# Output phase: cosine product scaled on ScalarE, GCN rows added by an accumulating DMA, means moved to ScalarE, stage timing shifted

A Trainium2 kernel in raw Bass, reviewed for correctness before it was run.

## The reference

~~~python
import numpy as np
import jax
import jax.numpy as jnp
def _softmax(x, axis=-1):
    return jax.nn.softmax(x, axis=axis)
def _gelu(x):
    return jax.nn.gelu(x, approximate=True)
def _silu(x):
    return jax.nn.silu(x)
def _sigmoid(x):
    return jax.nn.sigmoid(x)
def _layernorm(x, axis=-1, eps=1e-05):
    m = jnp.mean(x, axis=axis, keepdims=True)
    v = jnp.var(x, axis=axis, keepdims=True)
    return (x - m) / jnp.sqrt(v + eps)
def _scatter_add(tgt, idx, src, axis=0):
    return tgt.at[idx].add(src)
def _segment_sum(src, seg, n):
    return jax.ops.segment_sum(src, seg, n)
kernel_name = 'mk_gnn_resnorm_d1_gnn_r8_f0331b'
def setup_inputs(seed: int=0):
    np.random.seed(seed)
    _w = jnp.asarray
    def _rec_inputs():
        import jax
        import jax.numpy as jnp
        _gk = jax.random.key(seed)
        x = -0.0002117 + 1 * jax.random.normal(jax.random.fold_in(_gk, 1), (6250, 512), jnp.float32)
        _s = jax.random.randint(jax.random.fold_in(_gk, 2), (50000,), 0, 6250, jnp.int32)
        _d = jax.random.randint(jax.random.fold_in(_gk, 3), (50000,), 0, 6250, jnp.int32)
        _loop = jnp.arange(6250, dtype=jnp.int32)
        src = jnp.concatenate([_s, _d, _loop])
        dst = jnp.concatenate([_d, _s, _loop])
        _o = jnp.argsort(dst, stable=True)
        src = src[_o]
        dst = dst[_o]
        return (x, src, dst)
    x, src, dst = _rec_inputs()
    def _L0_gnn_setup():
        import jax, jax.numpy as jnp
        import numpy as np
        N, D = (6250, 512)
        E = 50000
        P_POW, M_SCALE, EPS = (2, 2, 1e-10)
        def _layer_norm(x, gamma, beta, eps=1e-05):
            mu = jnp.mean(x, axis=-1, keepdims=True)
            var = jnp.mean(jnp.square(x - mu), axis=-1, keepdims=True)
            return (x - mu) * jax.lax.rsqrt(var + eps) * gamma + beta
        def _former(Q, V):
            Q = jax.nn.relu(_layer_norm(Q, 1.0, 0.0))
            H = jnp.sum(Q, axis=1, keepdims=True) ** P_POW
            m = (jnp.max(H) - jnp.min(H)) * M_SCALE
            H = jnp.pi / (2.0 * m) * H
            cosQ = Q * jnp.cos(H)
            sinQ = Q * jnp.sin(H)
            out = cosQ @ (cosQ.T @ V) + sinQ @ (sinQ.T @ V)
            norm = cosQ @ jnp.sum(cosQ, axis=0)[:, None] + sinQ @ jnp.sum(sinQ, axis=0)[:, None] + EPS
            return out / norm
        def _gcn(x, edge_index, Wg, bg):
            loop = jnp.arange(N, dtype=edge_index.dtype)
            src = jnp.concatenate([edge_index[0], loop])
            dst = jnp.concatenate([edge_index[1], loop])
            deg = jax.ops.segment_sum(jnp.ones_like(src, dtype=x.dtype), dst, num_segments=N)
            dinv = jax.lax.rsqrt(jnp.maximum(deg, 1e-12))
            coef = (dinv[src] * dinv[dst])[:, None]
            xw = x @ Wg
            return jax.ops.segment_sum(xw[src] * coef, dst, num_segments=N) + bg
        key = jax.random.key(seed)
        ks = jax.random.split(key, 10)
        s = 1.0 / np.sqrt(D)
        return {'x': jax.random.normal(ks[0], (N, D), dtype=jnp.float32), 'edge_index': jax.random.randint(ks[1], (2, E), 0, N, dtype=jnp.int64), 'Wq': jax.random.uniform(ks[2], (D, D), jnp.float32, -s, s), 'bq': jax.random.uniform(ks[3], (D,), jnp.float32, -s, s), 'Wv': jax.random.uniform(ks[4], (D, D), jnp.float32, -s, s), 'bv': jax.random.uniform(ks[5], (D,), jnp.float32, -s, s), 'Wg': jax.random.uniform(ks[6], (D, D), jnp.float32, -s, s), 'bg': jax.random.uniform(ks[7], (D,), jnp.float32, -s, s), 'gamma': jnp.ones((D,), jnp.float32), 'beta': jnp.zeros((D,), jnp.float32)}
    _L0_gnn_all = _L0_gnn_setup()
    _L0_gnn_in = {k: v for k, v in _L0_gnn_all.items() if k in ('Wq', 'bq', 'Wv', 'bv', 'Wg', 'bg', 'gamma', 'beta')}
    del _L0_gnn_all
    return {'x': x, 'src': src, 'dst': dst, 'L0_gnn_Wq': _L0_gnn_in['Wq'], 'L0_gnn_bq': _L0_gnn_in['bq'], 'L0_gnn_Wv': _L0_gnn_in['Wv'], 'L0_gnn_bv': _L0_gnn_in['bv'], 'L0_gnn_Wg': _L0_gnn_in['Wg'], 'L0_gnn_bg': _L0_gnn_in['bg'], 'L0_gnn_gamma': _L0_gnn_in['gamma'], 'L0_gnn_beta': _L0_gnn_in['beta']}
def reference(x, src, dst, L0_gnn_Wq, L0_gnn_bq, L0_gnn_Wv, L0_gnn_bv, L0_gnn_Wg, L0_gnn_bg, L0_gnn_gamma, L0_gnn_beta):
    import jax
    import jax.numpy as jnp
    def _L0_gnn_ref(x, edge_index, Wq, bq, Wv, bv, Wg, bg, gamma, beta):
        import jax, jax.numpy as jnp
        import numpy as np
        N, D = (6250, 512)
        E = 50000
        P_POW, M_SCALE, EPS = (2, 2, 1e-10)
        def _layer_norm(x, gamma, beta, eps=1e-05):
            mu = jnp.mean(x, axis=-1, keepdims=True)
            var = jnp.mean(jnp.square(x - mu), axis=-1, keepdims=True)
            return (x - mu) * jax.lax.rsqrt(var + eps) * gamma + beta
        def _former(Q, V):
            Q = jax.nn.relu(_layer_norm(Q, 1.0, 0.0))
            H = jnp.sum(Q, axis=1, keepdims=True) ** P_POW
            m = (jnp.max(H) - jnp.min(H)) * M_SCALE
            H = jnp.pi / (2.0 * m) * H
            cosQ = Q * jnp.cos(H)
            sinQ = Q * jnp.sin(H)
            out = cosQ @ (cosQ.T @ V) + sinQ @ (sinQ.T @ V)
            norm = cosQ @ jnp.sum(cosQ, axis=0)[:, None] + sinQ @ jnp.sum(sinQ, axis=0)[:, None] + EPS
            return out / norm
        def _gcn(x, edge_index, Wg, bg):
            loop = jnp.arange(N, dtype=edge_index.dtype)
            src = jnp.concatenate([edge_index[0], loop])
            dst = jnp.concatenate([edge_index[1], loop])
            deg = jax.ops.segment_sum(jnp.ones_like(src, dtype=x.dtype), dst, num_segments=N)
            dinv = jax.lax.rsqrt(jnp.maximum(deg, 1e-12))
            coef = (dinv[src] * dinv[dst])[:, None]
            xw = x @ Wg
            return jax.ops.segment_sum(xw[src] * coef, dst, num_segments=N) + bg
        Q = jax.nn.relu(x @ Wq + bq)
        V = x @ Wv + bv
        out = _former(Q, V) + _gcn(x, edge_index, Wg, bg) + V
        out = _layer_norm(out, gamma, beta)
        out = jax.nn.relu(out)
        return out
    edge_index = jnp.stack([src, dst])
    x = _layernorm(x + _L0_gnn_ref(x, edge_index, L0_gnn_Wq, L0_gnn_bq, L0_gnn_Wv, L0_gnn_bv, L0_gnn_Wg, L0_gnn_bg, L0_gnn_gamma, L0_gnn_beta), axis=-1)
    return x
_drawn_inputs = setup_inputs
def setup_inputs(seed=0):
    import zlib
    import numpy as np
    out = dict(_drawn_inputs(seed))
    spreads = {'L0_gnn_gamma': (1.0, 0.2), 'L0_gnn_beta': (0.0, 0.1)}
    factors = {}
    for name, (base, spread) in spreads.items():
        noise = np.random.default_rng([zlib.crc32(name.encode()), seed]).standard_normal(out[name].shape)
        drawn = base * np.exp(spread * noise) if base else spread * noise
        out[name] = jnp.asarray(drawn.astype(out[name].dtype))
    for name, factor in factors.items():
        out[name] = (out[name] * factor).astype(out[name].dtype)
    return out
~~~

## The kernel before

This version passed the check below.

Parts that the change does not touch are left out, as marked.

~~~python
from contextlib import ExitStack
import numpy as np
import concourse.bass as bass
from concourse import mybir
F32 = mybir.dt.float32
F32R = mybir.dt.float32r
BF16 = mybir.dt.bfloat16
I32 = mybir.dt.int32
U32 = mybir.dt.uint32
U16 = mybir.dt.uint16
ALU = mybir.AluOpType
ACT = mybir.ActivationFunctionType
AX = mybir.AxisListType
P = 128
LEAD = 18
BIG = 4096.0
PI = float(np.pi)
TURN_HI = 6.28125
TURN_MID = float(np.float32(2 * np.pi - 6.28125))
TURN_LO = float(2 * np.pi - 6.28125 - TURN_MID)
ROUND = 12582912.0
HALF_PI = float(np.float32(np.pi / 2))
# ... lines 23 to 26 left out
def build_layer(nc, x, src, dst, Wq, bq, Wv, bv, Wg, bg, gamma, beta, out):
    N, D = x.shape
    E = src.shape[0]
    B = D // P
    TILES = -(-N // P)
    FULL = N // P
    TAIL = N - FULL * P
    CHUNKS = -(-E // P)
    GROUPS = -(-CHUNKS // P)
    HIST = -(-CHUNKS // TILES)
    PER_TILE = 18
    RING = 9
    SPLIT = 3
    AHEAD = 12
    LAY_OUT = 11
    COLS = GROUPS * P
    LN_EPS = 1e-5
    NORM_EPS = 1e-10
    QV_STEPS, COS_STEPS, SIN_STEPS, OUT_STEPS = 3, 6, 6, 3
    QV_LOOPS, COS_LOOPS, SIN_LOOPS = FULL // 3, FULL // 6, FULL // 6
    OUT_LOOPS = FULL // 3
    COS_SEQ = QV_LOOPS + 1
    SIN_SEQ = COS_SEQ + COS_LOOPS
    OUT_SEQ = SIN_SEQ + SIN_LOOPS
    assert B == 4 and TAIL and FULL == 48 and OUT_SEQ + OUT_LOOPS == TILES
    assert HIST * TILES <= COLS and CHUNKS + PER_TILE <= COLS and PER_TILE % RING == 0
    table = nc.dram_tensor("scaled_g", [TILES * P, D], F32).ap()
    values = nc.dram_tensor("values", [TILES * P, D], F32).ap()
    combined = nc.dram_tensor("gcn_plus_values", [TILES * P, D], F32).ap()
    turned_x = nc.dram_tensor("turned_x", [TILES * P, 2 * D], F32).ap()
    ctx = ExitStack()
    with ctx:
        def sb(name, shape, dt):
            return ctx.enter_context(nc.sbuf_tensor(name, shape, dt))
        def sem(name):
            return ctx.enter_context(nc.semaphore(name))
        def bank(name):
            return ctx.enter_context(nc.psum_tensor(name, [P, D], F32))
# ... lines 65 to 126 left out
        HALF = (-(-HIST // 2), HIST // 2)
        mod_hot = [stage[:, 2:6, :].rearrange("p a d -> p (a d)")[:, h * HALF[0] * 64:(h + 1) * HALF[0] * 64]
                   .bitcast(BF16).rearrange("p (c j) -> p c j", j=P) for h in range(2)]
        DIVW = TILES + 1
# ... lines 131 to 143 left out
        def tile_of(ap, t, w=D):
            return ap[:, t * w:(t + 1) * w] if isinstance(t, int) else ap[:, bass.ds(t * w, w)]
        def dram_rows(ap, t, r):
            return ap[t * P:t * P + r, :] if isinstance(t, int) else ap[bass.ds(t * P, r), :]
        def column(ap, c):
            return ap[:, c:c + 1] if isinstance(c, int) else ap[:, bass.ds(c, 1)]
        s = {}
        for name in (
            "setup_done", "pads_set", "dst_loaded", "src_loaded", "bias_loaded", "g_x_turned",
            "g_scaled", "table_written", "own_added", "own_loaded", "combined_stored",
            "combine_loaded", "m_split", "v_kept", "q_biased", "rows_bias_loaded",
            "moment_split", "o_turned", "consts_set", "columns_ready", "chunk_indexed", "extra_indexed",
            "chunk_rounded", "chunk_summed", "extra_landed", "extra_summed", "raw_rounded",
            "g_summed", "g_x_hi", "g_kept", "degrees_kept", "root_taken", "extra_rounded",
            "gcn_combined", "q_summed", "q_rect", "q_stats", "q_root", "q_scaled",
            "q_kept", "angle_ready", "cos_sin_ready", "m_summed", "m_hi", "moment_ready",
            "moment_hi", "sums_kept", "sums_turned", "cs_rounded", "o_products", "o_hi", "o_norm_ready", "o_stats1", "o_squared1", "o_squared2",
            "o_final", "o_scaled2", "dve_chain", "edges_f", "ident_ready", "raw_split",
            "edges_turned", "edges_kept", "limits_ready", "limits_turned", "ranges_ready",
            "ranges_turned", "schedule_ready", "dst_staged", "bins_used", "bins_ready", "g_x_split",
            "degrees_summed", "dinv_ready", "chunk_hot", "chunk_split",
            "extra_split", "gcn_summed", "v_summed", "spread_step", "extremes_turned",
            "factor_spread", "cs_split", "o_split", "o_normed", "o_root1", "o_stats2",
            "o_root2", "variance_linked", "factors_linked", "norm_linked", "mix_linked",
            "affine_linked", "o_factors_linked", "g_raw_loaded", "q_raw_loaded", "v_raw_loaded",
        ):
            s[name] = sem(name)
        landed = [sem(f"row_landed{n}") for n in range(RING)]
        g_x_loaded = [sem(f"g_x_loaded{n}") for n in range(2)]
        x_loaded = [sem(f"x_loaded{n}") for n in range(3)]
        xt_stored = [sem(f"xt_stored{n}") for n in range(4)]
        v_stored = [sem(f"v_stored{n}") for n in range(3)]
        mv_loaded = [sem(f"mv_loaded{n}") for n in range(2)]
        ox_loaded = [sem(f"ox_loaded{n}") for n in range(2)]
        oc_loaded = [sem(f"oc_loaded{n}") for n in range(4)]
        o_stored = [sem(f"o_stored{n}") for n in range(4)]
        block = ctx.enter_context(nc.Block())
        def wait_apart(eng, semaphore, value):
            value = eng.to_reg(value) if not isinstance(value, int) else value
            eng.wait_ge(s["setup_done"], 1)
            eng.wait_ge(semaphore, value)
        def surplus_of(eng, seq):
            return eng.value_load(column(schedule, seq + 2 * TILES), min_val=0, max_val=CHUNKS - 1)
        def surplus_range(eng, seq):
# ... lines 188 to 193 left out
        def after_last(n):
            return isinstance(n, int) and n > FULL
        def in_flight(k, i, steps, span):
            for back in (1, 0):
                for j in range(steps):
# ... lines 199 to 202 left out
        def _(sp):
# ... lines 204 to 214 left out
            def g_load(n, t, r):
                sp.wait_ge(s["g_x_turned"], freed(t, 2))
                sp.dma_start(stage[0:r, n, :], dram_rows(x, t, r)).then_inc(g_x_loaded[n], 16)
            def raw_load(raw, weight, arrived):
                sp.dma_start(raw, weight.rearrange("(k p) n -> p k n", p=P)).then_inc(s[arrived], 16)
# ... lines 220 to 238 left out
            def x_load(t, j):
                sp.wait_ge(s["q_summed"], freed(t, QV_STEPS))
                both = plain(operands[:, 0:6, :]).rearrange("p (l n) d -> p l n d", l=2)[:, :, j, :]
                sp.dma_start(both, xt_view(t)).then_inc(x_loaded[j], 16)
# ... lines 243 to 247 left out
            for t in range(0, TILES):
                sp.wait_ge(s["g_scaled"], t + 1)
                sp.dma_start(dram_rows(table, t, P), tile_of(nodes, t)).then_inc(s["table_written"], 16)
            sp.wait_ge(s["table_written"], 16 * TILES)
            def own_load(seq):
                sp.wait_ge(s["own_added"], freed(seq, 1))
                sp.dma_start(own_rows[:, :], dram_rows(table, seq, P)).then_inc(s["own_loaded"], 16)
            def combine_load(seq):
                sp.wait_ge(s["combined_stored"], seq * 16)
                sp.dma_start(combine[:, :], dram_rows(values, seq, P)).then_inc(s["combine_loaded"], 16)
            def v_is_stored(i):
                sp.wait_ge(v_stored[0], i * 16 + 16)
# ... lines 260 to 275 left out
            def v_load(g, slot, t):
                sp.wait_ge(s["m_split"], freed(g, 2))
                sp.dma_start(stage[:, slot, :], dram_rows(values, t, P)).then_inc(mv_loaded[slot], 16)
            def v_loads(sweep, loops, steps, seq0):
                for i in range(0, loops):
# ... lines 281 to 288 left out
            sp.dma_start(bias[:, 1, :], row(bg)).then_inc(s["rows_bias_loaded"], 16)
            sp.dma_start(bias[:, 0, :], row(gamma)).then_inc(s["rows_bias_loaded"], 16)
            v_load(0, 0, 0)
            v_loads(0, COS_LOOPS, COS_STEPS, COS_SEQ)
            v_load(TILES, 1, 0)
            v_loads(1, SIN_LOOPS, SIN_STEPS, SIN_SEQ)
            sp.wait_ge(s["moment_split"], 8)
            sp.dma_start(bias[:, 1, :], row(beta)).then_inc(s["rows_bias_loaded"], 16)
            def out_loads(n, r):
                sp.wait_ge(o_stored[n % 4], n // 4 * 16)
                sp.wait_ge(s["combined_stored"], n * 16 + 16)
                sp.dma_start(stage[:, 2 + n % 4, :], dram_rows(combined, n, P)).then_inc(oc_loaded[n % 4], 16)
                sp.wait_ge(s["o_stats2"], freed(n, 2))
                sp.dma_start(stage[0:r, n % 2, :], dram_rows(x, n, r)).then_inc(ox_loaded[n % 2], 16)
            def out_round(i):
                own_load(i + OUT_SEQ)
                for j in range(OUT_STEPS):
                    if j == 1:
                        combine_load(i + OUT_SEQ)
                    out_loads(i * OUT_STEPS + j, P)
            for i in range(0, OUT_LOOPS):
                out_round(i)
            out_loads(FULL, TAIL)
            for n in range(4):
                sp.wait_ge(o_stored[n], 16 * len(range(n, TILES, 4)))
        @block.gpsimd
        def _(pool):
# ... lines 316 to 337 left out
            def lay_out(seq):
# ... lines 339 to 341 left out
                if seq >= 2:
                    pool.wait_ge(s["chunk_hot"], done(chunk_number(seq - 2, PER_TILE - 1)))
                pool.tensor_copy(dst_slots[:, at:at + PER_TILE], dst_cols[:, bass.ds(first, PER_TILE)])\
                    .then_inc(s["dst_staged"], 1)
                if seq >= 2:
                    pool.wait_ge(s["chunk_rounded"], done(chunk_number(seq - 2, PER_TILE - 1)))
                pool.tensor_copy(index_slots[:, at:at + PER_TILE], src_cols[:, bass.ds(first, PER_TILE)])\
                    .then_inc(s["chunk_indexed"], 1)
                return surplus
            def gather_tile(seq, surplus):
                at = seq % 2 * PER_TILE
                pool.wait_ge(s["chunk_indexed"], done(seq))
                following = None
                for k in range(PER_TILE):
                    if k == LAY_OUT and seq + 1 < TILES:
                        following = lay_out(seq + 1)
                    if exists(chunk_number(seq, k) - RING):
                        pool.wait_ge(s["chunk_summed"], freed(chunk_number(seq, k), RING))
                    pool.indirect_dma_start(
                        out=plain(row_ring[k % RING]), out_offset=None, in_=table,
                        in_offset=bass.IndirectOffsetOnAxis(ap=index_slots[:, at + k:at + k + 1], axis=0)
                    ).then_inc(landed[k % RING], 16)
                with pool.If(surplus > 0):
                    first, end = surplus_range(pool, seq)
                    with pool.Fori(first + PER_TILE, end) as c:
                        had = pool.snap(extras_done)
                        wait_apart(pool, s["extra_summed"], had + LEAD)
                        pool.tensor_copy(extra_index[:, :], column(src_cols, c))\
                            .then_inc(s["extra_indexed"], 1)
                        wait_apart(pool, s["extra_indexed"], had + (1 + LEAD))
                        pool.indirect_dma_start(
                            out=plain(extra_row[:, :]), out_offset=None, in_=table,
                            in_offset=bass.IndirectOffsetOnAxis(ap=extra_index[:, :], axis=0)
                        ).then_inc(s["extra_landed"], 16)
                        pool.reg_add(extras_done, extras_done, 1)
                return following
            surplus = lay_out(0)
            for seq in range(0, TILES):
                surplus = gather_tile(seq, surplus)
        @block.scalar
        def _(act):
            for name in ("g_x_hi", "g_kept", "chunk_rounded", "q_rect", "q_root",
                         "q_kept", "m_hi", "o_hi", "o_root1", "o_root2", "o_scaled2"):
                act.sem_inc(s[name], LEAD)
            extras_done = act.alloc_register("act_extras")
            act.reg_mov(extras_done, 0)
            def round_weight(n, name, hi):
                act.wait_ge(s[name], 16)
                act.copy(hi, raws[n]).then_inc(s["raw_rounded"], 1)
            round_weight(0, "g_raw_loaded", g_hi)
            def g_step(t, n, r):
                turned = banks[1 + n][:, :].rearrange("p (b c) -> p b c", c=P)[:, :, 0:r]
                x_hi = operands[:, t % 4, :].rearrange("p (b c) -> p b c", c=P)[:, :, 0:r]
                act.wait_ge(s["g_x_turned"], done(t))
                act.wait_ge(s["g_summed"], freed(t, 4))
                act.wait_ge(xt_stored[t % 4], t // 4 * 16)
                act.copy(x_hi, turned).then_inc(s["g_x_hi"], 1)
# ... lines 399 to 421 left out
            def chunk(seq, k):
                n = chunk_number(seq, k)
                act.wait_ge(landed[k % RING], seq * (16 * PER_TILE // RING) + 16 * (k // RING + 1))
                act.wait_ge(s["chunk_summed"], freed(n, SPLIT))
                act.copy(hi_ring[k % SPLIT], plain(row_ring[k % RING])).then_inc(s["chunk_rounded"], 1)
            def extra_chunks(seq, surplus):
                with act.If(surplus > 0):
# ... lines 429 to 435 left out
            def store_combined(seq):
                if exists(seq):
                    act.wait_ge(s["gcn_combined"], done(seq))
                    act.dma_start(dram_rows(combined, seq, P), combine[:, :]).then_inc(s["combined_stored"], 16)
            def v_store(t, j):
                act.wait_ge(s["v_kept"], done(t))
                act.dma_start(dram_rows(values, t, P), stage[:, 3 + j, :]).then_inc(v_stored[j], 16)
            def q_rectify(t):
                q = tile_of(nodes, t)
                act.wait_ge(s["q_biased"], done(t))
                act.activation(q, q, ACT.Relu).then_inc(s["q_rect"], 1)
            def q_root(t, j):
                act.wait_ge(s["q_stats"], done(t))
                act.activation(stats[:, j, 2:3], stats[:, j, 1:2], ACT.Sqrt, bias=ln_eps).then_inc(s["q_root"], 1)
            def q_normalise(t, j):
                q = tile_of(nodes, t)
                act.wait_ge(s["q_scaled"], done(t))
                act.activation(q, q, ACT.Relu, scale=stats[:, j, 3:4], bias=stats[:, j, 4:5],
                               accum_out=column(row_sum, t)).then_inc(s["q_kept"], 1)
            def qv_round(i):
                for k in range(PER_TILE):
# ... lines 457 to 477 left out
            def m_round(sweep, g, slot, before, t):
                f_hi, v_hi = operands[:, 4 * slot, :], operands[:, 4 * slot + 2, :]
                act.wait_ge(s["m_summed"], freed(g, 2))
                act.copy(f_hi, tile_of(nodes, t))
                act.wait_ge(mv_loaded[slot], before * 16 + 16)
                act.activation(v_hi, stage[:, slot, :], ACT.Copy, scale=column(cos_sin, t * 2 + sweep))\
                    .then_inc(s["m_hi"], 1)
            def moments_hi(sweep):
                for b in range(B):
                    act.wait_ge(s["moment_ready"], 4 * sweep + b + 1)
                    act.copy(weights[:, 2 * sweep, b, :], stage[:, 2 + b, :]).then_inc(s["moment_hi"], 1)
            def m_rounds(sweep, loops, steps, seq0, span):
                for i in range(0, loops):
# ... lines 491 to 502 left out
            act.wait_ge(s["cos_sin_ready"], 1)
            act.copy(cs[:, :, 0:2], cos_sin[:, :].rearrange("p (t c) -> p t c", c=2)).then_inc(s["cs_rounded"], 1)
            m_round(0, 0, 0, 0, 0)
            m_rounds(0, COS_LOOPS, COS_STEPS, COS_SEQ, 3)
            m_round(1, TILES, 1, TILES // 2, 0)
            m_rounds(1, SIN_LOOPS, SIN_STEPS, SIN_SEQ, 3)
            def o_round(n, slot):
                act.wait_ge(s["o_turned"], done(n))
                act.wait_ge(s["o_products"], freed(n, 2))
                act.copy(operands[:, 2 * slot, :], turned_banks[slot][:, :]).then_inc(s["o_hi"], 1)
            def o_root(n, j, which):
                st = stats[:, j, :]
                act.wait_ge(s[f"o_stats{which}"], done(n))
                act.activation(operands[:, 5 + n % 2, :], stage[:, 2 + j, :], ACT.Square, bias=st[:, 1:2],
                               accum_out=st[:, 2:3]).then_inc(s[f"o_squared{which}"], 1)
                act.wait_ge(s[f"o_squared{which}"], n + 1)
                act.activation(st[:, 2:3], st[:, 2:3], ACT.Sqrt, bias=ln_eps, scale=1.0 / D)\
                    .then_inc(s[f"o_root{which}"], 1)
            def o_last(n, j, r):
                z = stage[0:r, 2 + j, :]
                act.wait_ge(s["o_final"], done(n))
                act.activation(z, z, ACT.Identity, scale=stats[0:r, j, 3:4], bias=stats[0:r, j, 4:5])\
                    .then_inc(s["o_scaled2"], 1)
                act.wait_ge(s["o_scaled2"], done(n))
                act.dma_start(dram_rows(out, n, r), z).then_inc(o_stored[j], 16)
            def out_round(i):
                for k in range(PER_TILE):
                    if i < OUT_LOOPS and k == AHEAD:
                        surplus = surplus_of(act, i + OUT_SEQ)
                    if i < OUT_LOOPS:
                        chunk(i + OUT_SEQ, k)
                    if k == 3:
                        store_combined(i + (OUT_SEQ - 1))
                    for n, j, at in in_flight(k, i, OUT_STEPS, 6):
                        if at == 3 and not after_last(n + 1):
                            o_round(n + 1, (n + 1) % 2)
                        if at == 10:
                            o_root(n, n % 4, 1)
                        if at == 13:
                            o_root(n, n % 4, 2)
                        if at == 16:
                            o_last(n, n % 4, TAIL if after_last(n + 1) else P)
                if i < OUT_LOOPS:
                    extra_chunks(i + OUT_SEQ, surplus)
            o_round(0, 0)
            out_round(0)
            for i in range(1, OUT_LOOPS):
                out_round(i)
            out_round(OUT_LOOPS)
        @block.vector
        def _(dve):
            def linked(name, item, count):
                step = [0]
                def link(ins, apart=False):
                    step[0] += 1
                    ins.then_inc(s[name], 1)
                    if apart:
                        wait_apart(dve, s[name], item * count + step[0])
                    else:
                        dve.wait_ge(s[name], item * count + step[0])
                return link
            link = linked("dve_chain", 0, 0)
# ... lines 565 to 599 left out
            def between_tiles(t):
# ... lines 601 to 621 left out
                if t == 10:
                    dve.tensor_reduce(lim_hi, grid, AX.X, ALU.max).then_inc(s["limits_ready"], 1)
                if t == 12:
                    dve.wait_ge(s["limits_turned"], 1)
# ... lines 626 to 768 left out
            for n, op in enumerate((ALU.max, ALU.min)):
                link(dve.tensor_reduce(small[:, n:n + 1], h[:, 0:FULL], AX.X, op))
                link(dve.tensor_tensor(small[0:TAIL, n:n + 1], small[0:TAIL, n:n + 1], h[0:TAIL, FULL:TILES], op))
            dve.tensor_scalar(small[:, 1:2], small[:, 1:2], -1.0, None, ALU.mult).then_inc(s["spread_step"], 1)
            dve.wait_ge(s["extremes_turned"], 1)
            link(dve.tensor_reduce(small[0:1, 2:3], banks[3][0:1, 0:P], AX.X, ALU.max))
# ... lines 775 to 777 left out
            link(dve.reciprocal(small[0:1, 5:6], small[0:1, 4:5]))
            dve.tensor_scalar(small[0:1, 6:7], small[0:1, 5:6], PI, None, ALU.mult).then_inc(s["spread_step"], 1)
            dve.wait_ge(s["factor_spread"], 1)
            link(dve.tensor_copy(small[:, 7:8], banks[2][:, 0:1]))
# ... lines 782 to 789 left out
            link(dve.scalar_tensor_tensor(turns, h, -1.0, h, ALU.mult, ALU.max))
            dve.tensor_scalar(pair[:, :, 0], turns, -1.0, HALF_PI, ALU.mult, ALU.add).then_inc(s["angle_ready"], 1)
            dve.wait_ge(s["cs_rounded"], 1)
            dve.tensor_tensor(both_parts[:, :], ident[0:4, 0:2], ident[0:4, 2:4], ALU.add)
            dve.tensor_tensor(cs[:, :, 2:4], pair, plain(cs[:, :, 0:2]), ALU.subtract).then_inc(s["cs_split"], 1)
            def m_split(sweep, g, slot, t):
                f_hi, f_lo = operands[:, 4 * slot, :], operands[:, 4 * slot + 1, :]
                v_hi, v_lo = operands[:, 4 * slot + 2, :], operands[:, 4 * slot + 3, :]
                dve.wait_ge(s["m_hi"], done(g))
                dve.tensor_tensor(f_lo, tile_of(nodes, t), plain(f_hi), ALU.subtract)
                dve.scalar_tensor_tensor(v_lo, stage[:, slot, :], column(cos_sin, t * 2 + sweep),
                                         plain(v_hi), ALU.mult, ALU.subtract).then_inc(s["m_split"], 1)
            def moments(sweep):
                dve.wait_ge(s["m_summed"], done(sweep * TILES + FULL))
                dve.wait_ge(s["rows_bias_loaded"], 32)
                if sweep == 0:
                    dve.tensor_copy(sum_rows, banks[7][0:4, :]).then_inc(s["sums_kept"], 1)
                    dve.wait_ge(s["sums_turned"], 1)
                    link(dve.tensor_copy(moment_sums[:, :], banks[2][:, 0:8]))
                    split_sums = moment_sums[:, :].rearrange("p (b c) -> p b c", c=2)
# ... lines 810 to 814 left out
                for b in range(B):
                    at = 2 * b + sweep
                    dve.scalar_tensor_tensor(stage[:, 2 + b, :], bias[:, 1, :], moment_sums[:, at:at + 1],
                                             banks[3 + b][:, :], ALU.mult, ALU.add).then_inc(s["moment_ready"], 1)
                for b in range(B):
                    dve.wait_ge(s["moment_hi"], 4 * sweep + b + 1)
                    dve.tensor_tensor(weights[:, 2 * sweep + 1, b, :], stage[:, 2 + b, :],
                                      plain(weights[:, 2 * sweep, b, :]), ALU.subtract)\
# ... lines 823 to 839 left out
            def o_split(n, slot):
                dve.wait_ge(s["o_hi"], done(n))
                dve.tensor_tensor(operands[:, 2 * slot + 1, :], turned_banks[slot][:, :],
                                  plain(operands[:, 2 * slot, :]), ALU.subtract).then_inc(s["o_split"], 1)
            def o_norm(n, slot):
                st = stats[:, 4 + slot, :]
                pair = cos_sin[:, 2 * n:2 * n + 2]
                link = linked("norm_linked", n, 2)
                dve.wait_ge(s["o_normed"], done(n))
                link(dve.tensor_tensor_reduce(st[:, 0:4].rearrange("p (l c) -> p l c", c=2),
                                              turned_banks[slot][:, 0:4].rearrange("p (l c) -> p l c", c=2),
                                              pair.unsqueeze(1).to_broadcast([P, 2, 2]), 1.0, NORM_EPS,
                                              ALU.mult, ALU.add, st[:, 6:7]))
                link(dve.reciprocal(st[:, 7:8], st[:, 6:7]))
                dve.tensor_scalar(st[:, 4:6], pair, st[:, 7:8], None, ALU.mult).then_inc(s["o_norm_ready"], 1)
            def less_mean(link, j, total):
                link(total)
                return dve.tensor_scalar(stats[:, j, 1:2], stats[:, j, 0:1], -1.0 / D, None, ALU.mult)
            def o_mix(n, j):
                z, slot = stage[:, 2 + j, :], n % 2
                link = linked("mix_linked", n, 2)
                dve.wait_ge(s["o_products"], done(n))
                dve.wait_ge(s["o_norm_ready"], done(n))
                dve.wait_ge(oc_loaded[j], n // 4 * 16 + 16)
                link(dve.scalar_tensor_tensor(z, banks[3 + 2 * slot][:, :], stats[:, 4 + slot, 4:5], z,
                                              ALU.mult, ALU.add))
                total = dve.scalar_tensor_tensor(z, banks[4 + 2 * slot][:, :], stats[:, 4 + slot, 5:6], z,
                                                 ALU.mult, ALU.add, accum_out=stats[:, j, 0:1])
                less_mean(link, j, total).then_inc(s["o_stats1"], 1)
            def o_affine(n, j):
                z, st = stage[:, 2 + j, :], stats[:, j, :]
                link = linked("affine_linked", n, 4)
                dve.wait_ge(s["o_root1"], done(n))
                link(dve.reciprocal(st[:, 3:4], st[:, 2:3]))
                link(dve.scalar_tensor_tensor(z, z, st[:, 1:2], bias[:, 0, :], ALU.add, ALU.mult))
                link(dve.scalar_tensor_tensor(z, z, st[:, 3:4], bias[:, 1, :], ALU.mult, ALU.add))
                dve.wait_ge(ox_loaded[n % 2], n // 2 * 16 + 16)
                total = dve.scalar_tensor_tensor(z, z, 0.0, stage[:, n % 2, :], ALU.max, ALU.add,
                                                 accum_out=st[:, 0:1])
                less_mean(link, j, total).then_inc(s["o_stats2"], 1)
            def o_factors(n, j):
                st = stats[:, j, :]
                link = linked("o_factors_linked", n, 1)
                dve.wait_ge(s["o_root2"], done(n))
                link(dve.reciprocal(st[:, 3:4], st[:, 2:3]))
                dve.tensor_tensor(st[:, 4:5], st[:, 1:2], st[:, 3:4], ALU.mult)\
                    .then_inc(s["o_final"], 1)
            def out_round(i):
                summing = i < OUT_LOOPS
                if not summing:
                    combine_tile(i + (OUT_SEQ - 1))
                for k in range(PER_TILE):
                    if summing and k == AHEAD:
                        surplus = surplus_of(dve, i + OUT_SEQ)
                    if summing:
                        chunk_step(i + OUT_SEQ, k)
                    for n, j, at in in_flight(k, i, OUT_STEPS, 6):
                        if at == 3 and not after_last(n + 1):
                            o_split(n + 1, (n + 1) % 2)
                        if at == 3:
                            o_norm(n, n % 2)
                        if at == 8:
                            o_mix(n, n % 4)
                        if at == 11:
                            o_affine(n, n % 4)
                        if at == 14:
                            o_factors(n, n % 4)
                if summing:
                    extra_chunks(i + OUT_SEQ, surplus)
            dve.wait_ge(s["rows_bias_loaded"], 48)
            o_split(0, 0)
            out_round(0)
            for i in range(1, OUT_LOOPS):
                out_round(i)
            out_round(OUT_LOOPS)
        @block.tensor
        def _(pe):
            for name in ("g_x_turned", "g_summed", "bins_used", "chunk_summed", "gcn_summed",
                         "v_summed", "q_summed", "m_summed", "o_turned", "o_normed", "o_products"):
                pe.sem_inc(s[name], LEAD)
            pe.sem_inc(s["extra_summed"], LEAD)
            extras_done = pe.alloc_register("pe_extras")
            pe.reg_mov(extras_done, 0)
            def products(out_ap, pairs, start, stop):
                for n, ((a_hi, a_lo), (b_hi, b_lo)) in enumerate(pairs):
                    pe.matmul(out_ap, a_hi, b_hi, start=start and n == 0, stop=False, skip_group_check=True)
                    pe.matmul(out_ap, a_hi, b_lo, start=False, stop=False, skip_group_check=True)
                    last = pe.matmul(out_ap, a_lo, b_hi, start=False, stop=stop and n == len(pairs) - 1,
# ... lines 928 to 955 left out
            def g_turn(t, i, n, r):
                pe.wait_ge(g_x_loaded[n], i * 16 + 16)
                pe.wait_ge(s["g_x_split"], freed(t, 2))
                turn(banks[1 + n], stage[:, n, :], r).then_inc(s["g_x_turned"], 1)
            def bins(t, half):
                pe.wait_ge(s["bins_ready"], done(t * 2 + half))
# ... lines 962 to 969 left out
            def g_tile(t, n, r):
                pe.wait_ge(s["g_x_split"], done(t))
                if t + 2 < TILES:
                    g_turn(t + 2, (t + 2) // 2, n, TAIL if t + 2 == FULL else P)
                pe.wait_ge(s["g_kept"], freed(t, 2))
                g_product(t, n, r, [0, 1])
                bins(t, 0)
# ... lines 977 to 989 left out
            def chunk(seq, k):
                slot = k % SPLIT
                if k == 0:
                    pe.wait_ge(s["gcn_combined"], freed(seq, 2))
                pe.wait_ge(s["chunk_split"], done(chunk_number(seq, k)))
                pe.matmul(gcn_banks[seq % 2][:, :], one_hot[:, slot, :], hi_ring[slot], start=k == 0, stop=False,
# ... lines 996 to 1068 left out
            def m_rounds(sweep, loops, steps, seq0, span):
# ... lines 1070 to 1073 left out
                for i in range(0, loops):
                    for k in range(PER_TILE):
                        for j in range(steps):
# ... lines 1077 to 1079 left out
                            if 0 <= at < span:
                                blocks = [at] if span == 4 else ([0, 1], [2], [3])[at]
                                last = m_products(sweep, (j + sweep) % 2, i * steps + j, P, blocks)
                                if at == span - 1:
                                    last.then_inc(s["m_summed"], 1)
                        if k == AHEAD:
                            surplus = surplus_of(pe, i + seq0)
                        chunk(i + seq0, k)
                    end_tile(i + seq0, surplus)
                pe.wait_ge(s["m_split"], done(FULL + sweep * TILES))
                m_products(sweep, sweep, FULL, TAIL, range(B)).then_inc(s["m_summed"], 1)
            pe.wait_ge(s["v_kept"], done(FULL))
            pe.wait_ge(s["q_biased"], done(FULL))
# ... lines 1093 to 1095 left out
            m_rounds(0, COS_LOOPS, COS_STEPS, COS_SEQ, 3)
            pe.wait_ge(s["sums_kept"], 1)
            for b in range(B):
                last = pe.matmul(banks[2][:, 2 * b:2 * b + 2], sum_rows[:, b * P:(b + 1) * P], both_parts[:, :],
                                 start=True, stop=True)
            last.then_inc(s["sums_turned"], 1)
            pe.wait_ge(s["moment_ready"], 4)
            m_rounds(1, SIN_LOOPS, SIN_STEPS, SIN_SEQ, 3)
            def o_turn(n, slot):
                pe.wait_ge(s["o_split"], freed(n, 2))
                pe.wait_ge(s["o_norm_ready"], freed(n, 2))
                turn(turned_banks[slot], tile_of(nodes, n), P).then_inc(s["o_turned"], 1)
            def o_pairs(slot, blocks):
                hi, lo = operands[:, 2 * slot, :], operands[:, 2 * slot + 1, :]
                return [(hi[:, b * P:(b + 1) * P], lo[:, b * P:(b + 1) * P]) for b in blocks]
            def o_norms(n, slot):
                pe.wait_ge(s["o_split"], done(n))
                both = turned_banks[slot]
                for b, (hi, lo) in enumerate(o_pairs(slot, range(B))):
                    pe.matmul(both[:, 0:4], hi, sums[:, b, :], start=b == 0, stop=False, skip_group_check=True)
                    last = pe.matmul(both[:, 0:2], lo, sums[:, b, 0:2], start=False, stop=b == B - 1,
                                     skip_group_check=True)
                last.then_inc(s["o_normed"], 1)
            def o_product(which, slot, blocks):
                pairs = [(f, (weights[:, 2 * which, b, :], weights[:, 2 * which + 1, b, :]))
                         for b, f in zip(blocks, o_pairs(slot, blocks))]
                return products(banks[3 + 2 * slot + which][:, :], pairs, blocks[0] == 0, blocks[-1] == B - 1)
            def out_round(i, steps):
                for k in range(PER_TILE if steps > 1 else 6):
                    for j in range(steps):
                        n, at, slot = i * OUT_STEPS + j, k - 6 * j, (i * OUT_STEPS + j) % 2
                        if at == 0:
                            if steps > 1:
                                o_turn(n + 1, (n + 1) % 2)
                            pe.wait_ge(s["o_split"], done(n))
                            pe.wait_ge(s["o_stats1"], freed(n, 2))
                            o_norms(n, slot)
                            o_product(0, slot, [0, 1])
                        if at in (1, 2):
                            o_product(0, slot, [at + 1])
                        if at == 3:
                            o_product(1, slot, [0, 1])
                        if at == 4:
                            o_product(1, slot, [2])
                        if at == 5:
                            o_product(1, slot, [3]).then_inc(s["o_products"], 1)
                    if steps > 1 and k == AHEAD:
                        surplus = surplus_of(pe, i + OUT_SEQ)
                    if steps > 1:
                        chunk(i + OUT_SEQ, k)
                if steps > 1:
# ... lines 1147 to 1152 left out
_INS = ["x", "src", "dst", "L0_gnn_Wq", "L0_gnn_bq", "L0_gnn_Wv", "L0_gnn_bv", "L0_gnn_Wg", "L0_gnn_bg",
        "L0_gnn_gamma", "L0_gnn_beta"]
def kernel(**inputs):
# ... lines 1156 to 1159 left out
    for name in _INS:
        a = np.ascontiguousarray(inputs[name])
        arrays[f"in_{name}"] = a
        args.append(nc.dram_tensor(f"in_{name}", a.shape, mybir.dt.from_np(a.dtype), kind="ExternalInput").ap())
    out = nc.dram_tensor("out", inputs["x"].shape, F32, kind="ExternalOutput").ap()
# ... lines 1165 to 1168 left out
~~~

## The change

The change takes work off VectorE in the output phase. ScalarE now scales the cosine product out of PSUM into the stage slot. A GpSimd-issued accumulating DMA then adds the stored `combined` rows, so VectorE only adds the sine product. ScalarE also forms the negative means that VectorE computed before, and later stages of each tile move by two steps to cover the added latency.

~~~diff
--- before.py
+++ after.py
@@ -156,16 +156,16 @@
             "chunk_rounded", "chunk_summed", "extra_landed", "extra_summed", "raw_rounded",
             "g_summed", "g_x_hi", "g_kept", "degrees_kept", "root_taken", "extra_rounded",
             "gcn_combined", "q_summed", "q_rect", "q_stats", "q_root", "q_scaled",
             "q_kept", "angle_ready", "cos_sin_ready", "m_summed", "m_hi", "moment_ready",
-            "moment_hi", "sums_kept", "sums_turned", "cs_rounded", "o_products", "o_hi", "o_norm_ready", "o_stats1", "o_squared1", "o_squared2",
+            "moment_hi", "sums_kept", "sums_turned", "cs_rounded", "o_products", "o_cosine", "o_added1", "o_mean1", "o_mean2", "o_hi", "o_norm_ready", "o_stats1", "o_squared1", "o_squared2",
             "o_final", "o_scaled2", "dve_chain", "edges_f", "ident_ready", "raw_split",
             "edges_turned", "edges_kept", "limits_ready", "limits_turned", "ranges_ready",
             "ranges_turned", "schedule_ready", "dst_staged", "bins_used", "bins_ready", "g_x_split",
             "degrees_summed", "dinv_ready", "chunk_hot", "chunk_split",
             "extra_split", "gcn_summed", "v_summed", "spread_step", "extremes_turned",
             "factor_spread", "cs_split", "o_split", "o_normed", "o_root1", "o_stats2",
-            "o_root2", "variance_linked", "factors_linked", "norm_linked", "mix_linked",
+            "o_root2", "variance_linked", "factors_linked", "norm_linked",
             "affine_linked", "o_factors_linked", "g_raw_loaded", "q_raw_loaded", "v_raw_loaded",
         ):
             s[name] = sem(name)
         landed = [sem(f"row_landed{n}") for n in range(RING)]
@@ -174,9 +174,9 @@
         xt_stored = [sem(f"xt_stored{n}") for n in range(4)]
         v_stored = [sem(f"v_stored{n}") for n in range(3)]
         mv_loaded = [sem(f"mv_loaded{n}") for n in range(2)]
         ox_loaded = [sem(f"ox_loaded{n}") for n in range(2)]
-        oc_loaded = [sem(f"oc_loaded{n}") for n in range(4)]
+        oc_added = [sem(f"oc_added{n}") for n in range(4)]
         o_stored = [sem(f"o_stored{n}") for n in range(4)]
         block = ctx.enter_context(nc.Block())
         def wait_apart(eng, semaphore, value):
             value = eng.to_reg(value) if not isinstance(value, int) else value
@@ -294,11 +294,8 @@
             v_loads(1, SIN_LOOPS, SIN_STEPS, SIN_SEQ)
             sp.wait_ge(s["moment_split"], 8)
             sp.dma_start(bias[:, 1, :], row(beta)).then_inc(s["rows_bias_loaded"], 16)
             def out_loads(n, r):
-                sp.wait_ge(o_stored[n % 4], n // 4 * 16)
-                sp.wait_ge(s["combined_stored"], n * 16 + 16)
-                sp.dma_start(stage[:, 2 + n % 4, :], dram_rows(combined, n, P)).then_inc(oc_loaded[n % 4], 16)
                 sp.wait_ge(s["o_stats2"], freed(n, 2))
                 sp.dma_start(stage[0:r, n % 2, :], dram_rows(x, n, r)).then_inc(ox_loaded[n % 2], 16)
             def out_round(i):
                 own_load(i + OUT_SEQ)
@@ -347,8 +344,16 @@
                     pool.wait_ge(s["chunk_rounded"], done(chunk_number(seq - 2, PER_TILE - 1)))
                 pool.tensor_copy(index_slots[:, at:at + PER_TILE], src_cols[:, bass.ds(first, PER_TILE)])\
                     .then_inc(s["chunk_indexed"], 1)
                 return surplus
+            def add_combined(step):
+                i, at_step = step // PER_TILE, step % PER_TILE
+                for n, j, at in in_flight(at_step, i, OUT_STEPS, 6) if step >= 0 else ():
+                    if at == 5:
+                        pool.wait_ge(s["o_added1"], done(n))
+                        pool.wait_ge(s["combined_stored"], n * 16 + 16)
+                        pool.dma_start(stage[:, 2 + n % 4, :], dram_rows(combined, n, P), accum_op=ALU.add)\
+                            .then_inc(oc_added[n % 4], 16)
             def gather_tile(seq, surplus):
                 at = seq % 2 * PER_TILE
                 pool.wait_ge(s["chunk_indexed"], done(seq))
                 following = None
@@ -360,8 +365,10 @@
                     pool.indirect_dma_start(
                         out=plain(row_ring[k % RING]), out_offset=None, in_=table,
                         in_offset=bass.IndirectOffsetOnAxis(ap=index_slots[:, at + k:at + k + 1], axis=0)
                     ).then_inc(landed[k % RING], 16)
+                    if seq >= OUT_SEQ:
+                        add_combined((seq - OUT_SEQ) * PER_TILE + k - RING)
                 with pool.If(surplus > 0):
                     first, end = surplus_range(pool, seq)
                     with pool.Fori(first + PER_TILE, end) as c:
                         had = pool.snap(extras_done)
@@ -377,12 +384,14 @@
                 return following
             surplus = lay_out(0)
             for seq in range(0, TILES):
                 surplus = gather_tile(seq, surplus)
+            for step in range(OUT_LOOPS * PER_TILE - RING, (OUT_LOOPS + 1) * PER_TILE):
+                add_combined(step)
         @block.scalar
         def _(act):
             for name in ("g_x_hi", "g_kept", "chunk_rounded", "q_rect", "q_root",
-                         "q_kept", "m_hi", "o_hi", "o_root1", "o_root2", "o_scaled2"):
+                         "q_kept", "m_hi", "o_hi", "o_root1", "o_root2", "o_scaled2", "o_added1", "o_mean1", "o_mean2"):
                 act.sem_inc(s[name], LEAD)
             extras_done = act.alloc_register("act_extras")
             act.reg_mov(extras_done, 0)
             def round_weight(n, name, hi):
@@ -509,11 +518,19 @@
             def o_round(n, slot):
                 act.wait_ge(s["o_turned"], done(n))
                 act.wait_ge(s["o_products"], freed(n, 2))
                 act.copy(operands[:, 2 * slot, :], turned_banks[slot][:, :]).then_inc(s["o_hi"], 1)
+            def o_scale(n):
+                act.wait_ge(s["o_cosine"], done(n))
+                act.wait_ge(s["o_norm_ready"], done(n))
+                act.wait_ge(o_stored[n % 4], n // 4 * 16)
+                act.activation(stage[:, 2 + n % 4, :], banks[3 + 2 * (n % 2)][:, :], ACT.Copy,
+                               scale=stats[:, 4 + n % 2, 4:5]).then_inc(s["o_added1"], 1)
             def o_root(n, j, which):
                 st = stats[:, j, :]
                 act.wait_ge(s[f"o_stats{which}"], done(n))
+                act.activation(st[:, 1:2], st[:, 0:1], ACT.Copy, scale=-1.0 / D).then_inc(s[f"o_mean{which}"], 1)
+                act.wait_ge(s[f"o_mean{which}"], done(n))
                 act.activation(operands[:, 5 + n % 2, :], stage[:, 2 + j, :], ACT.Square, bias=st[:, 1:2],
                                accum_out=st[:, 2:3]).then_inc(s[f"o_squared{which}"], 1)
                 act.wait_ge(s[f"o_squared{which}"], n + 1)
                 act.activation(st[:, 2:3], st[:, 2:3], ACT.Sqrt, bias=ln_eps, scale=1.0 / D)\
@@ -535,13 +552,15 @@
                         store_combined(i + (OUT_SEQ - 1))
                     for n, j, at in in_flight(k, i, OUT_STEPS, 6):
                         if at == 3 and not after_last(n + 1):
                             o_round(n + 1, (n + 1) % 2)
-                        if at == 10:
+                        if at == 4:
+                            o_scale(n)
+                        if at == 12:
                             o_root(n, n % 4, 1)
-                        if at == 13:
+                        if at == 15:
                             o_root(n, n % 4, 2)
-                        if at == 16:
+                        if at == 18:
                             o_last(n, n % 4, TAIL if after_last(n + 1) else P)
                 if i < OUT_LOOPS:
                     extra_chunks(i + OUT_SEQ, surplus)
             o_round(0, 0)
@@ -851,33 +870,24 @@
                                               pair.unsqueeze(1).to_broadcast([P, 2, 2]), 1.0, NORM_EPS,
                                               ALU.mult, ALU.add, st[:, 6:7]))
                 link(dve.reciprocal(st[:, 7:8], st[:, 6:7]))
                 dve.tensor_scalar(st[:, 4:6], pair, st[:, 7:8], None, ALU.mult).then_inc(s["o_norm_ready"], 1)
-            def less_mean(link, j, total):
-                link(total)
-                return dve.tensor_scalar(stats[:, j, 1:2], stats[:, j, 0:1], -1.0 / D, None, ALU.mult)
             def o_mix(n, j):
                 z, slot = stage[:, 2 + j, :], n % 2
-                link = linked("mix_linked", n, 2)
                 dve.wait_ge(s["o_products"], done(n))
-                dve.wait_ge(s["o_norm_ready"], done(n))
-                dve.wait_ge(oc_loaded[j], n // 4 * 16 + 16)
-                link(dve.scalar_tensor_tensor(z, banks[3 + 2 * slot][:, :], stats[:, 4 + slot, 4:5], z,
-                                              ALU.mult, ALU.add))
-                total = dve.scalar_tensor_tensor(z, banks[4 + 2 * slot][:, :], stats[:, 4 + slot, 5:6], z,
-                                                 ALU.mult, ALU.add, accum_out=stats[:, j, 0:1])
-                less_mean(link, j, total).then_inc(s["o_stats1"], 1)
+                dve.wait_ge(oc_added[j], n // 4 * 16 + 16)
+                dve.scalar_tensor_tensor(z, banks[4 + 2 * slot][:, :], stats[:, 4 + slot, 5:6], z,
+                                         ALU.mult, ALU.add, accum_out=stats[:, j, 0:1]).then_inc(s["o_stats1"], 1)
             def o_affine(n, j):
                 z, st = stage[:, 2 + j, :], stats[:, j, :]
-                link = linked("affine_linked", n, 4)
+                link = linked("affine_linked", n, 3)
                 dve.wait_ge(s["o_root1"], done(n))
                 link(dve.reciprocal(st[:, 3:4], st[:, 2:3]))
                 link(dve.scalar_tensor_tensor(z, z, st[:, 1:2], bias[:, 0, :], ALU.add, ALU.mult))
                 link(dve.scalar_tensor_tensor(z, z, st[:, 3:4], bias[:, 1, :], ALU.mult, ALU.add))
                 dve.wait_ge(ox_loaded[n % 2], n // 2 * 16 + 16)
-                total = dve.scalar_tensor_tensor(z, z, 0.0, stage[:, n % 2, :], ALU.max, ALU.add,
-                                                 accum_out=st[:, 0:1])
-                less_mean(link, j, total).then_inc(s["o_stats2"], 1)
+                dve.scalar_tensor_tensor(z, z, 0.0, stage[:, n % 2, :], ALU.max, ALU.add,
+                                         accum_out=st[:, 0:1]).then_inc(s["o_stats2"], 1)
             def o_factors(n, j):
                 st = stats[:, j, :]
                 link = linked("o_factors_linked", n, 1)
                 dve.wait_ge(s["o_root2"], done(n))
@@ -897,13 +907,13 @@
                         if at == 3 and not after_last(n + 1):
                             o_split(n + 1, (n + 1) % 2)
                         if at == 3:
                             o_norm(n, n % 2)
-                        if at == 8:
+                        if at == 10:
                             o_mix(n, n % 4)
-                        if at == 11:
+                        if at == 13:
                             o_affine(n, n % 4)
-                        if at == 14:
+                        if at == 16:
                             o_factors(n, n % 4)
                 if summing:
                     extra_chunks(i + OUT_SEQ, surplus)
             dve.wait_ge(s["rows_bias_loaded"], 48)
@@ -914,9 +924,9 @@
             out_round(OUT_LOOPS)
         @block.tensor
         def _(pe):
             for name in ("g_x_turned", "g_summed", "bins_used", "chunk_summed", "gcn_summed",
-                         "v_summed", "q_summed", "m_summed", "o_turned", "o_normed", "o_products"):
+                         "v_summed", "q_summed", "m_summed", "o_turned", "o_normed", "o_cosine", "o_products"):
                 pe.sem_inc(s[name], LEAD)
             pe.sem_inc(s["extra_summed"], LEAD)
             extras_done = pe.alloc_register("pe_extras")
             pe.reg_mov(extras_done, 0)
@@ -1127,14 +1137,17 @@
                         if at == 0:
                             if steps > 1:
                                 o_turn(n + 1, (n + 1) % 2)
                             pe.wait_ge(s["o_split"], done(n))
-                            pe.wait_ge(s["o_stats1"], freed(n, 2))
+                            pe.wait_ge(s["o_added1"], freed(n, 2))
                             o_norms(n, slot)
                             o_product(0, slot, [0, 1])
                         if at in (1, 2):
-                            o_product(0, slot, [at + 1])
+                            cosine = o_product(0, slot, [at + 1])
+                            if at == 2:
+                                cosine.then_inc(s["o_cosine"], 1)
                         if at == 3:
+                            pe.wait_ge(s["o_stats1"], freed(n, 2))
                             o_product(1, slot, [0, 1])
                         if at == 4:
                             o_product(1, slot, [2])
                         if at == 5:
~~~

## The check

The check is the build for the chip, then a run in the instruction-level simulator with its race detector on. The run must end, and the outputs must be finite and agree with the reference within bounds. The ways it can end:

A. it passes
B. a data race: two accesses to the same memory (SBUF, PSUM or DRAM) that nothing orders, a PSUM bank conflict among them
C. a semaphore race: a wait that different increments can meet, or an increment or clear that is not ordered with a wait and can change what the wait sees
D. deadlock or hang: instructions wait on each other for ever, whether the build finds the cycle, the simulator stops, or the run times out
E. NaN or inf turns up in an output or on the way
F. wrong values: finite, but they differ from the reference by more than the check allows
G. a read of memory that was never written or still holds another tile's data, or an access out of bounds
H. the build refuses the kernel: no space, an operand or instruction that the hardware rules do not allow, or a check of the builder such as low-precision accumulation
I. the chip stops the program with an error

## The review, before the run

Timing model: a tile starts at step `6n`, with 18 steps per round. The body of `in_flight` is not shown. The PE code (`at = k - 6 * j`) and the `back` loop imply `at = k + 18*back - 6*j`.

**Least trusted place: the last tile's schedule on ScalarE.**
- `o_last` moved from `at == 16` to `at == 18`. The closing call is still `out_round(OUT_LOOPS)`, and its loop is still `for k in range(PER_TILE)`.
- Tile 48 is `j = 0` of round 16, since `OUT_LOOPS = 48 // 3 = 16`. There `at = k`, which reaches at most 17. `at == 18` would need round 17, step 0, which no engine emits. Globally, 6·48 + 18 = 306, and the last step is 17·18 − 1 = 305.
- Tiles 45, 46 and 47 reach `at == 18` at steps 0, 6 and 12 of round 16, so they are stored. `o_last(48)` is never generated.
- SP ends with `sp.wait_ge(o_stored[n], 16 * len(range(n, TILES, 4)))`. For `n = 0` the range is 0, 4, …, 48: 13 tiles, or 208. Only 12 stores increment `o_stored[0]`, giving 192. SP waits for ever, and rows 6144 to 6249 of `out` stay unwritten.
- If `in_flight` instead caps `at` below 18, no tile is stored. `o_scale(4)` then hangs on `o_stored[0]`. Both readings hang.
- The other moved stages fit round 16: `o_root` at 12 and 15, and `o_mix`, `o_affine` and `o_factors` at 10, 13 and 16. GpSimd's extra loop reaches step 305, which covers tile 48's `at == 5`.

**Stage slot `2 + n % 4`.** `o_scale` waits for `o_stored[n % 4]`, so the store of tile `n - 4` has landed. GpSimd waits for `o_added1` and `combined_stored`, and VectorE waits for `oc_added[j]`. Each semaphore has one add in flight, and the target `n // 4 * 16 + 16` matches. The earlier moment data in these slots is ordered before `o_scale(0)` through VectorE's later `o_norm_ready`. Safe.

**PSUM.** ScalarE reads bank `3 + 2*slot` after `o_cosine`, incremented by the matmul for cosine block 3. PE refills that bank only after `o_added1` `freed(n, 2)`. The sine bank is guarded by `o_stats1` `freed(n, 2)` at `at == 3`. The two banks are distinct. Safe.

**Stats.** `o_mix` no longer waits for `o_norm_ready`. The order still holds through `o_scale`, `o_added1`, the DMA and `oc_added`. `o_norm(n)` overwrites the cosine factor after `o_normed`, which PE issues after waiting for `o_added1(n-2)`, and the sine factor after VectorE's own wait for `o_root1(n-2)`, which ScalarE increments after waiting for `o_stats1(n-2)`. The mean column is written after `o_stats`, and a wait on `o_mean` precedes its use as a bias. Safe.

**Counts.** `o_cosine`, `o_added1`, `o_mean1` and `o_mean2` all receive `LEAD` on their producing engine. `affine_linked` drops to 3, matching three links. Semaphores stay under the 256 on the core, of which some are reserved.

**GpSimd order.** The add for tile `n` follows gather `6n + 14`, which needs only chunk `6n + 5` summed. `o_mix(n)` at step `6n + 10` can therefore be served. For `j = 1` the add is issued in the next tile, after the surplus block. Two surplus chunks in one tile could lock there, because the second waits for `extra_summed` while VectorE waits for `oc_added`. A tile has about 2176 ± 45 edges, or 17 to 19 chunks, so a surplus above 1 is very unlikely.

**Legality and numerics.** The Trainium skill's DMA page says accumulate during DMA belongs to the GpSimd path, and this add is issued there. Both sides look like fp32. The sum is the same up to addition order.

**SP.** Removing the combined load leaves the `x` loads paced by `o_stats2`, at VectorE steps `6n + 13`. No cycle was found.

The hang comes at the end of the program, and nothing found earlier should trip the race detector.

Chances: A 3%, B 4%, C 1%, D 88%, E 1%, F 1%, G 1%, H 1%, I 0%.

Forecast: D.

## The result

The version deadlocked.

~~~text
DeadlockException: Deadlock detected!
simulate(): machine quiescent with 5 timeline(s) still parked — deadlock:
  core 0 I-1012: parked on SemWait { wait: SyncWait { sync_type: semaphore, id: 229, ant_name: Some("o_stored0"), wait_mode: sem_ge_imm, wait_value: Some(208), wait_reg: None }, receive_overhead_ns: 0 }
  core 0 I-38198: parked on SemWait { wait: SyncWait { sync_type: semaphore, id: 97, ant_name: Some("barrier_Pool_Activation_PE_DVE_SP_release"), wait_mode: sem_ge_imm, wait_value: Some(1), wait_reg: None }, receive_overhead_ns: 4 }
  core 0 I-38200: parked on SemWait { wait: SyncWait { sync_type: semaphore, id: 97, ant_name: Some("barrier_Pool_Activation_PE_DVE_SP_release"), wait_mode: sem_ge_imm, wait_value: Some(1), wait_reg: None }, receive_overhead_ns: 12 }
  core 0 I-38202: parked on SemWait { wait: SyncWait { sync_type: semaphore, id: 97, ant_name: Some("barrier_Pool_Activation_PE_DVE_SP_release"), wait_mode: sem_ge_imm, wait_value: Some(1), wait_reg: None }, receive_overhead_ns: 11 }
  core 0 I-38206: parked on SemWait { wait: SyncWait { sync_type: semaphore, id: 96, ant_name: Some("barrier_Pool_Activation_PE_DVE_SP_gather"), wait_mode: sem_ge_imm, wait_value: Some(4), wait_reg: None }, receive_overhead_ns: 8 }
  The program has branches, so an instruction said to be still to come may never run.
  Core 0: SP is stuck at I-1012 (EventSemaphore, just after kernel.py:299): o_stored0 (Sem229) is 192 and must be >= 208. Everything found on this core that adds to it has run; ACT I-16075 (DMACopy, kernel.py:544) is the last in program order.
  Core 0: DVE is stuck at I-38202 (EventSemaphore, just after kernel.py:895): barrier_Pool_Activation_PE_DVE_SP_release (Sem97) is 0 and must be >= 1. PL I-38207 (EventSemaphore) would add 4, but comes 1 instruction after I-38206, where PL is stuck.
  Core 0: PE is stuck at I-38200 (EventSemaphore, just after kernel.py:937): barrier_Pool_Activation_PE_DVE_SP_release (Sem97) is 0 and must be >= 1. PL I-38207 (EventSemaphore) would add 4, but comes 1 instruction after I-38206, where PL is stuck.
  Core 0: PL is stuck at I-38206 (EventSemaphore, just after kernel.py:354): barrier_Pool_Activation_PE_DVE_SP_gather (Sem96) is 3 and must be >= 4. SP I-38203 (Drain) would add 1, but comes 3 instructions after I-1012, where SP is stuck.
  Core 0: ACT is stuck at I-38198 (EventSemaphore, just after kernel.py:536): barrier_Pool_Activation_PE_DVE_SP_release (Sem97) is 0 and must be >= 1. PL I-38207 (EventSemaphore) would add 4, but comes 1 instruction after I-38206, where PL is stuck.
~~~

## The repair

A later version passed the same check. Against the failing version:

~~~diff
--- before.py
+++ after.py
@@ -553,19 +553,19 @@
                     for n, j, at in in_flight(k, i, OUT_STEPS, 6):
                         if at == 3 and not after_last(n + 1):
                             o_round(n + 1, (n + 1) % 2)
                         if at == 4:
                             o_scale(n)
                         if at == 12:
                             o_root(n, n % 4, 1)
                         if at == 15:
                             o_root(n, n % 4, 2)
-                        if at == 18:
+                        if at == 17:
                             o_last(n, n % 4, TAIL if after_last(n + 1) else P)
                 if i < OUT_LOOPS:
                     extra_chunks(i + OUT_SEQ, surplus)
             o_round(0, 0)
             out_round(0)
             for i in range(1, OUT_LOOPS):
                 out_round(i)
             out_round(OUT_LOOPS)
         @block.vector
~~~

## Why

**The lines.** On ScalarE the change moves the final scale-and-store of each tile from `if at == 16:` to `if at == 18:`. The loop around it is unchanged: `for k in range(PER_TILE):` with `PER_TILE = 18`, and a closing `out_round(OUT_LOOPS)`. The closing round had room for offsets up to 17 for the last tile, and 18 is one past that.

**The arithmetic.** The generator `in_flight(k, i, OUT_STEPS, 6)` is partly omitted, but its two visible loops and PE's `at = k - 6 * j` give the offset as `k + 18*back - 6*j` for tile `n`. `OUT_LOOPS = FULL // 3 = 16`, so the closing round is round 16 and tile 48 is its `j = 0`.
- Tiles 45, 46 and 47 come through `back = 1`. They reach 18 at `k` = 0, 6 and 12, so their stores are emitted.
- Tile 48 has `at = k`, at most 17. `o_last(48)` would need `k` = 18, or a round 17, and neither is generated.

**From the missing call to the message.** In the file, SP's block comes first. It ends with `sp.wait_ge(o_stored[n], 16 * len(range(n, TILES, 4)))`. For `n = 0` the tiles are 0, 4, …, 48, which is 13 tiles or 208. ScalarE's block comes later and holds the only increments in the code shown, in `o_last`. It emits 12 of them for this semaphore, tiles 0 to 44, which gives 192.

The tool says the same: "o_stored0 (Sem229) is 192 and must be >= 208. Everything found on this core that adds to it has run". SP is therefore not caught in a cycle. It waits for an increment that does not exist in the program.

The other four parked engines follow from this. GpSimd is at the end barrier with the gather semaphore at 3 of 4, because SP's Drain comes after the stuck wait. ScalarE, PE and VectorE wait for the release that GpSimd would send next.

The value 192 also settles a doubt about `in_flight`. Had it cut offsets off below 18, no tile would have been stored, and `o_scale(4)` would have waited on `o_stored[0]` first.

**The repair.** The only changed line is `at == 18` to `at == 17`. Tile 48 then reaches it at `k` = 17 of round 16, the last step that exists. The 13th store is emitted and `o_stored[0]` reaches 208. Tiles with `j` = 1 and `j` = 2 reach 17 at `k` = 5 and 11 of the following round.

Data order does not depend on the step number, because `o_last` still waits for `o_final`, which VectorE increments from `o_factors` at 16. This is a cure. The missing store writes rows 6144 to 6249 of `out`. Lowering SP's wait would only have silenced the hang and left those rows unwritten (not run).

The rest of the change, meaning the accumulating DMA, `o_scale`, the means on ScalarE and the semaphore counts, stays as it was in the version that passed.

**Not settled.** The passing run does not show whether a tile with two surplus chunks could lock GpSimd. The tool does not name the missing tile; that comes from counting.

## On a chip

Yes. SP would wait on a count that no instruction can complete, which the Trainium skill's page "Debugging Trainium Hangs" lists among the causes of kernel-level hangs, and the code shows that the last 106 rows of `out` would never be stored. No run on a chip is shown.

## The review in hindsight

The review was right in letter, semaphore and both values. The deciding step was to take the largest moved offset and test it on the last tile instead of a middle one: "`at == 18` would need round 17, step 0, which no engine emits." It then carried that through to the final drain, 12 stores against 13, and got the 192 and 208 that the tool later printed.

It also dealt with the omitted body of `in_flight` by working out the other reading, a cut below 18, and found that it hangs too. The forecast therefore did not rest on unseen lines; the run chose the first reading.

It checked the other moved offsets against the same closing round, so the fault was confined to one stage on one engine, which is where the one-line repair acts. No real flaw shows: none of its other worries is contradicted by either run.

## What to carry to other kernels

When a stage of a statically unrolled pipeline is moved later, compare its new offset with the length of the closing round for the last item, on every engine. Middle items spill into the next round and hide the loss; the last item has no next round. Then count the increments actually generated against the final waits: here 12 stores against a wait for 13 showed the fault without a run.
